# A change to a kernel

A Trainium2 kernel in raw Bass. Each change is traced through the code before it is run; then its result is given, and at the end why.

## The inputs

From the reference program:

~~~python
kernel_name = 'mk_seq_postln_d1_jaxref_r4_6d01df'
~~~

The reference program's inputs, by name, type and shape:

~~~text
L0_attn_x: float32 [16, 512, 256]
L0_attn_Wq: float32 [256, 256]
L0_attn_bq: float32 [256]
L0_attn_Wk: float32 [256, 256]
L0_attn_bk: float32 [256]
L0_attn_Wv: float32 [256, 256]
L0_attn_bv: float32 [256]
L0_attn_Wo: float32 [256, 256]
L0_attn_bo: float32 [256]
L0_ffn_wqkv: float32 [2, 256, 1536]
L0_ffn_q_scale: float32 [2, 64]
L0_ffn_k_scale: float32 [2, 64]
L0_ffn_wo: float32 [2, 512, 256]
L0_ffn_ln_g: float32 [2, 256]
L0_ffn_ln_b: float32 [2, 256]
L0_ffn_w1: float32 [2, 256, 1364]
L0_ffn_b1: float32 [2, 1364]
L0_ffn_w2: float32 [2, 682, 256]
L0_ffn_b2: float32 [2, 256]
~~~

## The kernel

This version passes the check below. Parts that the changes do not touch are left out, as marked.

~~~python
from contextlib import ExitStack
import numpy as np
import concourse.bass as bass
from concourse import mybir
F32 = mybir.dt.float32
F32R = mybir.dt.float32r
BF16 = mybir.dt.bfloat16
ACT = mybir.ActivationFunctionType
ALU = mybir.AluOpType
AX = mybir.AxisListType
P = 128
SEQS, SEQ, CH = 16, 512, 256
TILES = SEQ // P
CT = CH // P
# ... lines 15 to 19 left out
def need(engine, sem, value):
    if not (isinstance(value, int) and value <= 0):
        engine.wait_ge(sem, value)
def lagged(n, u, lag, steps):
    return (n, 0, u - lag) if u >= lag else (n - 1, 1, u - lag + steps)
def exists(n):
    return not isinstance(n, int) or 0 <= n < SEQS
def less_at_of(ready_at, u):
    return [(i, 1) for i in range(4) if u == ready_at[i] + 2] + [(i, 0) for i in range(4) if u == ready_at[i] + 1]
def head_attention(nc, ctx, x_in, w, x_out, consts, W0=None, raw=None):
    ident, identr, half = consts["ident"], consts["identr"], consts["minus_half"]
    minus_identb = consts["minus_identb"]
    def sb(name, shape, dtype=F32):
        return ctx.enter_context(nc.sbuf_tensor("a_" + name, shape, dtype))
    def sem(name):
        return ctx.enter_context(nc.semaphore("a_" + name))
    def bank(name, shape=(P, 512)):
# ... lines 37 to 53 left out
    oT = [sb(f"oT{i}", [P, CT, P]) for i in range(2)]
    resid = [sb(f"r{i}", [P, CH]) for i in range(2)]
    stats, carrier, mv = sb("stats", [P, 6]), sb("carrier", [P, 1]), [sb(f"mv{i}", [P, 2]) for i in range(2)]
    vareps, rstd, shift = ([sb(f"{n}{i}", [P, 1]) for i in range(2)] for n in ("ve", "rs", "sh"))
    normed = [sb(f"n{i}", [P, CH]) for i in range(2)]
    S = bank("S", (P, HEADS, P))
# ... lines 60 to 89 left out
    s_oT = sem("oT")
# ... lines 91 to 100 left out
    READY_AT = tuple(at[1] for at in QK_AT)
# ... lines 102 to 118 left out
    def parts_at(u):
        first = [(i, part) for i in range(4) if u == READY_AT[i] + 1 for part in range(2)]
        last = [(i, 2) for i in range(4) if u == READY_AT[i] + 2]
        return first[:1] + last + first[1:]
# ... lines 123 to 130 left out
    def _(sp):
# ... lines 132 to 134 left out
        def load_rows(n, qt):
            need(sp, s_r, TILES * n + qt - 1)
# ... lines 137 to 150 left out
        sp.dma_start(bo_row[:], w["bo"].unsqueeze(0)).then_inc(s_w, 16)
# ... lines 152 to 183 left out
    def _(pool):
        def sum_heads(n, u):
            U = UNITS * n + u
            e = probs[u % NE]
            need(pool, s_zt, 2 * U)
# ... lines 189 to 191 left out
            need(pool, s_z, U - 3)
            nc.gpsimd.tensor_tensor(z4[u % 4][:], z8[:, 0:4], z8[:, 4:8], ALU.add).then_inc(s_zt, 1)
        def normalise(n, u):
            e = probs[u % NE][:, DVE_HEADS:]
            pool.wait_ge(s_zi, UNITS * n + u + 1)
            nc.gpsimd.tensor_tensor(e, e, zinv[u % 2][:].unsqueeze(1).to_broadcast([P, HEADS - DVE_HEADS, P]),
                                    ALU.mult).then_inc(s_pp, 1)
        def rstd_of(n, qt):
            m = TILES * n + qt
            pool.wait_ge(s_st, 3 * m + 3)
            need(pool, s_n, m - 1)
# ... lines 203 to 218 left out
    def _(act):
        def evacuate_xT(n):
            for ct in range(CT):
                act.wait_ge(s_pt, 8 * n + ct + 1)
                nc.scalar.activation(xT[:, ct], B[ct][:], ACT.Copy).then_inc(s_xT, 1)
# ... lines 224 to 235 left out
        def normalise_rows(nn, qt):
            m = TILES * nn + qt
            act.wait_ge(s_sh, m + 1)
            need(act, s_out[qt % 2], 16 * (2 * nn + qt // 2))
            nc.scalar.activation(normed[qt % 2][:], resid[qt % 2][:], ACT.Identity, bias=shift[qt % 2][:, 0:1],
                                 scale=rstd[qt % 2][:, 0:1]).then_inc(s_n, 1)
        def one(n, par, r):
            for u in units_of(n):
                if exists(n):
                    U = UNITS * n + u
                    need(act, s_av, U - NE + 1)
                    for b in range(4):
                        hs = slice(4 * b, 4 * b + 4)
# ... lines 249 to 256 left out
                if uu % TILES == TILES - 1 and exists(nn):
                    qt = uu // TILES
                    act.wait_ge(s_av, UNITS * nn + uu + 1)
                    need(act, s_Y, TILES * nn + qt - 1)
                    nc.scalar.activation(oT[qt % 2][:], O[:, 0:CT], ACT.Copy).then_inc(s_oT, 1)
# ... lines 262 to 268 left out
    def _(dve):
        def evacuate_v(n, par, j):
            need(dve, s_av, UNITS * (n - 1))
# ... lines 272 to 274 left out
            for e in range(2):
                last = nc.vector.tensor_tensor(
                    v_pad[par][:, 2 * j:2 * j + 2, :, 48 * e:48 * e + HDIM], src[:, :, :, e],
                    bias[:, :, e].unsqueeze(1).to_broadcast([P, 2, HEADS // 2, HDIM]), ALU.add)
# ... lines 279 to 290 left out
        def one(n, par, r):
            for u in units_of(n):
                if exists(n):
                    U = UNITS * n + u
                    dve.wait_ge(s_S, U + 1)
                    need(dve, s_sub, 4 * U - 4)
# ... lines 297 to 301 left out
                if exists(nn):
# ... lines 303 to 306 left out
                    need(dve, s_av, U)
                    no, _, uo = lagged(n, u, 4, UNITS)
                    if uo % TILES == TILES - 1 and exists(no):
                        dve.wait_ge(s_oT, TILES * no + uo // TILES + 1)
                    nc.vector.reciprocal(ZI, Z).then_inc(s_zr, 1)
                if residual_now:
# ... lines 313 to 315 left out
                    need(dve, s_n, TILES * nr + qt - 1)
                    nc.vector.tensor_tensor(resid[qt % 2][:], Y, x_res[qt % 2][:], ALU.add).then_inc(s_r, 1)
                if exists(nn):
                    dve.wait_ge(s_zr, U + 1)
                    need(dve, s_pp, U - 1)
                    nc.vector.tensor_copy(zinv[uu % 2][:], ZI).then_inc(s_zi, 1)
                    e = probs[uu % NE][:, :DVE_HEADS]
                    nc.vector.tensor_tensor(e, e, ZI.unsqueeze(1).to_broadcast([P, DVE_HEADS, P]),
                                            ALU.mult).then_inc(s_p, 1)
                nn, back, uu = lagged(n, u, 8, UNITS)
                if uu % TILES == TILES - 1 and exists(nn):
# ... lines 327 to 329 left out
                    need(dve, s_n, m - 1)
                    nc.vector.tensor_scalar(shift[qt % 2][:], mv[qt % 2][:, 0:1], rstd[qt % 2][:, 0:1], -1.0,
                                            ALU.mult, ALU.mult).then_inc(s_sh, 1)
# ... lines 333 to 350 left out
    def _(pe):
        def piece_free(n, piece):
            if piece < 2:
                need(pe, s_vv, 2 * n - 1 + piece)
# ... lines 355 to 358 left out
        def transpose_x(n):
            for ct in range(CT):
                piece_free(n, ct)
                for t in range(TILES):
                    last = nc.tensor.transpose(B[ct][:, t * P:(t + 1) * P], x_tok[:, t, ct * P:(ct + 1) * P], ident[:])
                last.then_inc(s_pt, 1)
        def project_qk(n, i, k):
# ... lines 366 to 370 left out
            last = nc.tensor.matmul(B[ot][:], (wq, wk)[which][:, k, ot * P:(ot + 1) * P], xT[:, k],
                                    start=(k == 0), stop=(k == CT - 1), skip_group_check=True)
            if k == CT - 1:
                last.then_inc(s_pt, 1)
        def less_part(n, i, part):
            which, ot = divmod(i, CT)
            pe.wait_ge(s_part, part_count(n, i, part))
            nc.tensor.matmul(B[ot][:], minus_identb[:], parts[which][:, part, ot], start=False, stop=True,
                             skip_group_check=True).then_inc(s_less, 1)
        def project_v(n, tile, k):
# ... lines 381 to 383 left out
            last = nc.tensor.matmul(B[j][:, t * CH:(t + 1) * CH], xT[:, k, tile * P:(tile + 1) * P], wv[:, k],
                                    start=(k == 0), stop=(k == CT - 1), skip_group_check=True)
            if t == 1 and k == CT - 1:
                last.then_inc(s_pt, 1)
        def output(n, uu):
            qt = uu // TILES
            m = TILES * n + qt
            pe.wait_ge(s_oT, m + 1)
            nc.tensor.matmul(Y, ones_b[:], bo_rows[:], start=True, stop=False, skip_group_check=True)
            for k in range(CT):
                last = nc.tensor.matmul(Y, oT[qt % 2][:, k], wo[:, k], start=False, stop=(k == CT - 1),
                                        skip_group_check=True)
            last.then_inc(s_Y, 1)
        def scores_bank(n, par, r, u, b):
# ... lines 398 to 403 left out
            need(pe, s_exp, 4 * U - 3 + b)
# ... lines 405 to 410 left out
        def less_max(U, u):
            pe.wait_ge(s_nm, U + 1)
            for b in range(4):
                nc.tensor.matmul(S[:, 4 * b:4 * b + 4], identr[:],
                                 negmax[u % 2][:].unsqueeze(1).to_broadcast([P, 4, P]),
                                 start=False, stop=True, skip_group_check=True).then_inc(s_sub, 1)
        def times_v(nn, uu, pn, part):
            qt, kt = uu // TILES, uu % TILES
            t, e = divmod(part, 2)
            if part == 0:
                if kt == 0:
                    need(pe, s_oT, TILES * nn + qt)
# ... lines 423 to 427 left out
            for g in range(4):
                last = nc.tensor.matmul(
                    O[32 * g:32 * g + 32, t], v_pad[pn][:, kt, 4 * t + g, 32 * e:32 * e + 32],
                    probs[uu % NE][:, JH * t + 2 * g + e], start=(kt == 0 and t == 0 and e == 0),
                    stop=(kt == TILES - 1 and e == 1 and t == 1), tile_position=(0, 32 * g),
                    skip_group_check=True)
            if part == 3:
                last.then_inc(s_av, 1)
        def sum_z(nn, uu):
            U = UNITS * nn + uu
            need(pe, s_zr, U)
            pe.wait_ge(s_zt, 2 * U + 2)
            for j in range(4):
                last = nc.tensor.matmul(Z, ident[:], z4[uu % 4][:, j], start=(j == 0), stop=(j == 3),
                                        skip_group_check=True)
# ... lines 443 to 500 left out
def make_constants(nc, ctx):
    def sb(name, shape, dtype=F32):
        return ctx.enter_context(nc.sbuf_tensor("c_" + name, shape, dtype))
    c = {"ident": sb("ident", [P, P]), "identr": sb("identr", [P, P], F32R),
# ... lines 505 to 507 left out
    with nc.Block() as block:
        @block.gpsimd
        def _(pool):
            nc.gpsimd.memset(c["minus_half"][:], -0.5).then_inc(s_i, 1)
            nc.gpsimd.memset(c["ident"][:], 0.0).then_inc(s_i, 1)
            pool.wait_ge(s_i, 2)
            nc.gpsimd.affine_select(out=c["ident"][:], in_=c["ident"][:], compare_op=ALU.not_equal, fill=1.0, base=0,
                                    pattern=[[-1, P]], channel_multiplier=1).then_inc(s_i, 1)
        @block.vector
        def _(dve):
            dve.wait_ge(s_i, 3)
            nc.vector.tensor_copy(c["identr"][:], c["ident"][:]).then_inc(s_i, 1)
            nc.vector.tensor_copy(c["identb"][:], c["ident"][:]).then_inc(s_i, 1)
            nc.vector.tensor_scalar(c["minus_identb"][:], c["ident"][:], -1.0, None, ALU.mult).then_inc(s_i, 1)
# ... lines 522 to 524 left out
LHEADS, LDIM = 8, 64
INNER = LHEADS * LDIM
HID = int(CH * 4 * 2 / 3)
CHUNKS = -(-HID // P)
HC = -(-HID // CHUNKS)
LAST = HID - (CHUNKS - 1) * HC
ALL_SEQS = LAYERS * SEQS
ALL_TILES = ALL_SEQS * TILES
MASKED = -1e30
PAIRS = INNER // P
IH = INNER // P
def layer_of(n):
    return n // SEQS
def load_layer(nc, ctx, tag):
    def sb(name, shape, dtype=F32):
        return ctx.enter_context(nc.sbuf_tensor(f"w{tag}_" + name, shape, dtype))
    return {"o": sb("o", [P, IH, CH]), "w2": sb("w2", [P, CHUNKS, CH]),
# ... lines 542 to 545 left out
    name, layer = SPLITS[j]
# ... lines 547 to 559 left out
def layers(nc, ctx, x_a, x_b, y_out, w, W, raw, consts):
    ident, half, identb = consts["ident"], consts["minus_half"], consts["identb"]
    def sb(name, shape, dtype=F32):
        return ctx.enter_context(nc.sbuf_tensor("b_" + name, shape, dtype))
    def sem(name):
        return ctx.enter_context(nc.semaphore("b_" + name))
    def bank(name, shape=(P, 512)):
        return ctx.enter_context(nc.psum_tensor("b_" + name, list(shape), F32))
    x_tok = [sb(f"x{i}", [P, TILES, CH]) for i in range(2)]
    x2 = [sb(f"x2{i}", [P, TILES, CH]) for i in range(2)]
    base_tab = sb("base_tab", [P, TILES, 4, LDIM])
    tab = [sb("tab0", [P, TILES, 4, LDIM]), base_tab]
# ... lines 572 to 577 stand in the diff
    w1 = sb("w1", [P, 2, CT, 2 * HID], F32R)
# ... lines 579 to 584 stand in the diff
    ssc = sb("ssc", [P, 2 * LHEADS])
    ln_ss, guess = sb("ln_ss", [P, 2 * LHEADS]), sb("guess", [P, 2 * LHEADS])
    newton, three_halves = sb("newton", [P, 2 * LHEADS]), sb("three_halves", [P, 2 * LHEADS])
    rn = [sb(f"rn{i}", [P, 2 * LHEADS]) for i in range(2)]
    qT = sb("qT", [P, 2, PAIRS, P], F32R)
    kT = sb("kT", [P, 2, PAIRS, 2, P], F32R)
    v = sb("v", [P, TILES, INNER])
    mx = sb("mx", [P, 4])
    nb = [sb(f"nb{i}", [P, 4]) for i in range(2)]
    probs = [sb(f"p{i}", [P, 4, 2 * P]) for i in range(2)]
# ... lines 595 to 601 stand in the diff
    mv, ve, rstd, shift = ([sb(f"{n}{i}", [P, 2]) for i in range(2)] for n in ("mv", "ve", "rstd", "shift"))
    hn = sb("hn", [P, CH])
    hnT = sb("hnT", [P, 2, CT, SEQ], F32R)
    hnT32 = sb("hnT32", [P, CT, P])
    a_sb = [sb(f"a{i}", [P, CHUNKS, 2 * P]) for i in range(2)]
    g_sb = [sb(f"g{i}", [P, CHUNKS, 2 * P]) for i in range(2)]
    xo = [sb(f"xo{i}", [P, 2, CH]) for i in range(2)]
    x0 = [sb(f"x0{i}", [P, 2, CH]) for i in range(2)]
    fstats = sb("fstats", [P, 2, 6])
    fmv, fve, frstd = (sb(n, [P, 2, 2]) for n in ("fmv", "fve", "frstd"))
    y = x0
    X = [bank(f"X{i}") for i in range(3)]
    SB = bank("S", (P, 4, 2 * P))
    M = bank("M")
    F = [bank(f"F{i}", (P, 2, 2 * P)) for i in range(2)]
    s_w = sem("weights")
    s_c = sem("constants")
    s_tab = sem("tables")
    s_x = [sem(f"x_loaded{i}") for i in range(2)]
# ... lines 621 to 626 stand in the diff
    s_high, s_split = sem("weights_high"), sem("weights_split")
    s_q, s_k, s_v = sem("q"), sem("k"), sem("v")
    s_sq = sem("squares")
    s_ve = sem("v_evacuated")
    s_rot = sem("rot_products")
    s_ss = sem("sums_of_squares")
    s_qr = sem("q_rotated")
    s_ks = sem("k_sum")
    s_ls = sem("ln_squares")
    s_gs = sem("norms_guessed")
    s_nw = sem("newton_step")
    s_rn = sem("norms")
    s_kr = sem("k_rotated")
    s_qkT = sem("qkT")
    s_qkTe = sem("qkT_evacuated")
    s_qkTl = sem("qkT_low")
    s_S = sem("scores")
    s_mx = sem("row_max")
    s_nb = sem("exp_bias")
    s_pr = sem("probs")
    s_PT = sem("probs_transposed")
# ... lines 648 to 656 stand in the diff
    s_st = sem("ln_stats")
    s_rs = sem("ln_rstd")
    s_lsh = sem("ln_shift")
    s_hn = sem("ln_normed")
    s_F = sem("F")
    s_Fg = sem("F_gate")
    s_Fa = sem("F_value")
    s_ge = sem("gelu")
    s_um = [sem("gated_first"), sem("gated_second")]
    s_w2 = sem("w2")
    s_xo = sem("xo")
    s_fs = sem("final_stats")
# ... lines 669 to 673 left out
    def split_weights(j):
        dst, cols = (wqkv, 3 * INNER) if SPLITS[j][0] == "wqkv" else (w1, 2 * HID)
        return raw[:, :, 0:cols], dst[:, HIGH], dst[:, LOW]
    def split_at(n, w_):
        return {(0, 2): 1, (SEQS - 1, 2): 2, (SEQS, 3): 3}.get((n, w_)) if isinstance(n, int) else None
# ... lines 679 to 683 left out
    def gated(engine, unit, n, w_, t):
# ... lines 685 to 687 left out
        cols = slice(t * P, (t + 1) * P)
        engine.wait_ge(s_ge, 2 * m + h + 1)
        engine.wait_ge(s_Fa, 3 * (TILES * m + 2 * h + 2))
        unit.tensor_tensor(a_sb[h][0:HC, 0:CHUNKS - 1, cols], a_sb[h][0:HC, 0:CHUNKS - 1, cols],
                           g_sb[h][0:HC, 0:CHUNKS - 1, cols], ALU.mult)
        unit.tensor_tensor(a_sb[h][0:LAST, CHUNKS - 1, cols], a_sb[h][0:LAST, CHUNKS - 1, cols],
                           g_sb[h][0:LAST, CHUNKS - 1, cols], ALU.mult).then_inc(s_um[t], 1)
    def tile_exists(t):
        return not isinstance(t, int) or 0 <= t < ALL_TILES
    def seq_exists(n):
        return not isinstance(n, int) or 0 <= n < ALL_SEQS
    def sequences(engine, one):
# ... lines 700 to 703 left out
        for layer, first, end in ((0, 4, SEQS - 2), (1, SEQS + 2, 2 * SEQS - 2)):
            with engine.Fori(0, (end - first) // 2) as i:
                for j in range(2):
                    one(2 * i + (first + j), j, i + first // 2, lambda d: layer)
# ... lines 708 to 712 left out
    def _(sp):
# ... lines 714 to 720 left out
        H = LDIM // 2
        for layer in range(LAYERS):
# ... lines 723 to 728 left out
        def one(n, par, r, layer):
            for w_ in range(TILES):
                T = TILES * n + w_
                j = {(0, 0): 1, (0, 3): 2, (SEQS - 1, 3): 3}.get((n, w_)) if isinstance(n, int) else None
# ... lines 733 to 736 left out
                if tile_exists(T - 1):
# ... lines 738 to 755 left out
                if w_ == (2 if isinstance(n, int) and n == SEQS + 1 else 1) and seq_exists(n + 1) and seq_exists(n):
                    need(sp, s_x2, TILES * n)
                    if isinstance(n, int) and SEQS <= n + 1 <= SEQS + 2:
# ... lines 759 to 764 left out
                        sp.wait_ge(s_stored[h], 16 * m)
                        sp.dma_start(x0[h][:], x_a[bass.ts(m - SEQS, 1), h * 2 * P:(h + 1) * 2 * P, :]
                                     .rearrange("a (t p) c -> p (a t) c", p=P)).then_inc(s_x0[h], 16)
                if isinstance(n, int) and n == ALL_SEQS + 1 and w_ == 2:
                    break
        sequences(sp, one)
        for h in range(2):
            sp.wait_ge(s_stored[h], 16 * ALL_SEQS)
    @block.gpsimd
    def _(pool):
        def rotate(t):
            pool.wait_ge(s_rot, 2 * t + 1)
# ... lines 777 to 782 stand in the diff
            pool.wait_ge(s_nw, 3 * t + 1)
            nc.gpsimd.tensor_tensor(newton[:], newton[:], ssc[:], ALU.mult).then_inc(s_nw, 1)
            pool.wait_ge(s_nw, 3 * t + 2)
            nc.gpsimd.tensor_tensor(newton[:], newton[:], three_halves[:], ALU.add).then_inc(s_nw, 1)
            pool.wait_ge(s_nw, 3 * t + 3)
            need(pool, s_pr, 2 * t - 2)
# ... lines 789 to 800 stand in the diff
            nc.gpsimd.affine_select(out=mask[i][:, 1 - i], in_=mask[i][:, 1 - i], compare_op=ALU.is_ge, fill=MASKED,
                                    base=0, pattern=[[1, P]], channel_multiplier=-1).then_inc(s_c, 1)
        rotate(0)
        norms(0, 0)
# ... lines 805 to 814 stand in the diff
                    rotate(T + 1)
                if tile_exists(T + 1):
                    norms(T + 1, (w_ + 1) % 2)
                if w_ % 2 == 0:
                    h, d, m = finished_half(n, w_)
                    if seq_exists(m) and layer(-d) == LAYERS - 1:
                        j = 2 * (m - SEQS) + h
                        pool.wait_ge(s_fs, 6 * j + 6)
                        nc.gpsimd.tensor_tensor(frstd[:, :, 0], fve[:, :, 0], half[:, 0:2], ALU.pow).then_inc(s_fr, 1)
                if tile_exists(T - 1):
                    p = (w_ + 1) % 2
                    pool.wait_ge(s_st, 4 * (T - 1) + 4)
                    need(pool, s_hn, T - 2)
                    nc.gpsimd.tensor_tensor(rstd[p][:, 0:1], ve[p][:, 0:1], half[:, 0:1], ALU.pow).then_inc(s_rs, 1)
                if w_ % 2 == 0:
                    gated(pool, nc.gpsimd, n, w_, 1)
                if isinstance(n, int) and n == ALL_SEQS + 1 and w_ == 2:
                    break
# ... lines 833 to 846 stand in the diff
                need(act, s_hnl, T - 2)
                for ct in range(CT):
# ... lines 849 to 855 stand in the diff
            for dst, src in ((hn[:, 0:P], x2[par2][:, w2_, 0:P]), (hn[:, P:CH], hs[:, w2_])):
                last = nc.scalar.activation(dst, src, ACT.Identity, bias=shift[p][:, 0:1], scale=rstd[p][:, 0:1])
            last.then_inc(s_hn, 1)
        def squares(t):
            act.wait_ge(s_q, t + 1)
            need(act, s_ss, 2 * t - 1)
            nc.scalar.activation(sq[:, 0], X[0][:], ACT.Square).then_inc(s_sq, 1)
            act.wait_ge(s_k, t + 1)
            nc.scalar.activation(sq[:, 1], X[1][:], ACT.Square).then_inc(s_sq, 1)
        def guess_norms(t):
            act.wait_ge(s_ss, 2 * t + 2)
            nc.scalar.activation(ln_ss[:], ssc[:], ACT.Ln, scale=-2.0).then_inc(s_ls, 1)
            act.wait_ge(s_ls, t + 1)
            need(act, s_rn, t)
            nc.scalar.activation(guess[:], ln_ss[:], ACT.Exp, scale=-0.5).then_inc(s_gs, 1)
        def evacuate_v(t, w_):
            act.wait_ge(s_v, t + 1)
            need(act, s_AV, t - 2)
            nc.scalar.activation(v[:, w_], X[2][:], ACT.Copy).then_inc(s_ve, 1)
        def gate(T, i, w_, layer):
            c = 3 * (w_ % 2) + i
            rows = HC if c < CHUNKS - 1 else LAST
            act.wait_ge(s_F, 3 * (T - TILES) + i + 1)
            nc.scalar.activation(g_sb[w_ // 2][0:rows, c], F[i % 2][0:rows, 1], ACT.Identity,
                                 bias=W[layer(-1)]["b1"][0:rows, 1, c:c + 1]).then_inc(s_Fg, 1)
        def split_high(j):
            need(act, s_raw, 16 * j)
            if j == 2:
                act.wait_ge(s_v, TILES * SEQS)
            if j == 3:
                act.wait_ge(s_F, 3 * TILES * SEQS)
            src, high, _ = split_weights(j)
# ... lines 888 to 895 stand in the diff
        evacuate_v(0, 0)
        def one(n, par, r, layer):
            for w_ in range(TILES):
                T = TILES * n + w_
                p = w_ % 2
                live, feed = tile_exists(T), seq_exists(n - 1)
                if tile_exists(T - 2):
                    layernorm(T - 2, p, (w_ - 2) % TILES, par if w_ >= 2 else 1 - par)
                if live:
                    act.wait_ge(s_qkT, 2 * T + 1)
                    nc.scalar.activation(qT[:, HIGH], X[0][:].rearrange("p (b q) -> p b q", q=P), ACT.Copy).then_inc(s_qkTe, 1)
                    act.wait_ge(s_qkT, 2 * T + 2)
                    nc.scalar.activation(kT[:, HIGH, :, p], X[1][:].rearrange("p (b q) -> p b q", q=P), ACT.Copy
                                         ).then_inc(s_qkTe, 1)
# ... lines 910 to 919 stand in the diff
                    squares(T + 1)
                if live:
                    act.wait_ge(s_PT, 2 * T + 1)
                    evacuate_PT(w_, 0)
                if w_ % 2 == 0:
                    h, d = (1, 2) if w_ == 0 else (0, 1)
                    m = n - d
                    if seq_exists(m):
                        act.wait_ge(s_Fg, 3 * (TILES * m + 2 * h + 2))
# ... lines 929 to 937 stand in the diff
                    exps(T, w_, 1)
                if tile_exists(T + 1):
                    evacuate_v(T + 1, (w_ + 1) % TILES)
                if feed:
                    gate(T, 2, w_, layer)
                if live:
                    act.wait_ge(s_PT, 2 * T + 2)
                    evacuate_PT(w_, 1)
                if split_at(n, w_) is not None:
                    split_high(split_at(n, w_))
                if isinstance(n, int) and n == ALL_SEQS + 1 and w_ == 2:
                    break
        def keys(w_):
            return slice(0, P) if w_ == 0 else slice(0, 2 * P)
        def exps(T, w_, hf):
            act.wait_ge(s_nb, 2 * T + hf + 1)
            for e in range(2):
                for ps in range(2):
                    i, h = 2 * e + ps, 4 * hf + 2 * ps + e
                    last = nc.scalar.activation(probs[hf][:, i, keys(w_)], SB[:, i, keys(w_)], ACT.Exp,
                                                bias=nb[hf][:, i:i + 1], scale=rn[w_ % 2][:, h:h + 1],
                                                accum_out=rs[w_ % 2][:, h:h + 1])
            last.then_inc(s_pr, 1)
        def evacuate_PT(w_, hf):
            nc.scalar.activation(PT[hf][:, :, keys(w_)], SB[:, :, keys(w_)], ACT.Copy).then_inc(s_PTe, 1)
        sequences(act, one)
    @block.vector
    def _(dve):
        def rot_products(t, w_, layer):
            for i in range(2):
                dve.wait_ge(s_sq, 2 * t + i + 1)
                need(dve, s_qkT, 2 * t - 1 + i)
                src = X[i][:].rearrange("p (h d) -> p h d", d=LDIM)
                rows = tab[layer][:, w_]
                cos = rows[:, 2 * i].unsqueeze(1).to_broadcast([P, LHEADS, LDIM])
                sin = rows[:, 2 * i + 1].unsqueeze(1).to_broadcast([P, LHEADS, LDIM])
                H = LDIM // 2
                nc.vector.tensor_tensor(t1[i][:], src, cos, ALU.mult)
                nc.vector.tensor_tensor(t2[i][:, :, 0:H], src[:, :, H:LDIM], sin[:, :, 0:H], ALU.mult)
                nc.vector.tensor_tensor(t2[i][:, :, H:LDIM], src[:, :, 0:H], sin[:, :, H:LDIM], ALU.mult
                                        ).then_inc(s_rot, 1)
            nc.vector.tensor_reduce(out=ss[:].rearrange("p (a h) -> p a h", a=2), in_=sq[:], axis=AX.X, op=ALU.add
                                    ).then_inc(s_ss, 1)
            dve.wait_ge(s_ss, 2 * t + 1)
            need(dve, s_rn, t)
            nc.vector.tensor_scalar(ssc[:], ss[:], 1e-24, -0.5, ALU.max, ALU.mult).then_inc(s_ss, 1)
        def scale_k(t, p):
            dve.wait_ge(s_rn, t + 1)
            nc.vector.tensor_tensor(t1[1][:], t1[1][:], rn[p][:, LHEADS:2 * LHEADS].unsqueeze(2)
                                    .to_broadcast([P, LHEADS, LDIM]), ALU.mult).then_inc(s_kr, 1)
        def low_qkT(T, i, p):
            dst, high = ((qT[:, LOW], qT[:, HIGH]), (kT[:, LOW, :, p], kT[:, HIGH, :, p]))[i]
# ... lines 990 to 992 left out
        def row_max(T, w_, hf):
            cols = slice(0, P) if w_ == 0 else slice(0, 2 * P)
            dve.wait_ge(s_S, 2 * T + hf + 1)
            nc.vector.tensor_reduce(out=mx[:], in_=SB[:, :, cols], axis=AX.X, op=ALU.max).then_inc(s_mx, 1)
            dve.wait_ge(s_mx, 2 * T + hf + 1)
            nc.vector.scalar_tensor_tensor(
                out=nb[hf][:].rearrange("p (e s) -> p e s", e=2), in0=mx[:].rearrange("p (e s) -> p e s", e=2),
                scalar=-1.0, in1=rn[w_ % 2][:, 4 * hf:4 * hf + 4].rearrange("p (s e) -> p e s", e=2),
                op0=ALU.mult, op1=ALU.mult).then_inc(s_nb, 1)
        def value(T, i, w_, layer):
            c = 3 * (w_ % 2) + i
            rows = HC if c < CHUNKS - 1 else LAST
            dve.wait_ge(s_Fg, 3 * (T - TILES) + i + 1)
            nc.vector.tensor_scalar(a_sb[w_ // 2][0:rows, c], F[i % 2][0:rows, 0],
                                    W[layer(-1)]["b1"][0:rows, 0, c:c + 1], None, ALU.add).then_inc(s_Fa, 1)
        def split_low(j):
            dve.wait_ge(s_high, j + 1)
            src, high, low = split_weights(j)
            nc.vector.tensor_tensor(low, src, high, ALU.subtract).then_inc(s_split, 1)
        def low_hT(T, w_):
            p = (w_ + 1) % 2
            dve.wait_ge(s_hTe, T + 2)
            nc.vector.tensor_tensor(hT0[p][:, LOW], X[2][:, 0:P], hT0[p][:, HIGH], ALU.subtract)
            nc.vector.tensor_tensor(hT1[p][:, LOW, 1:P + 1], X[2][:, P:2 * P], hT1[p][:, HIGH, 1:P + 1], ALU.subtract)
# ... lines 1017 to 1023 stand in the diff
        for layer in range(LAYERS):
            need(dve, s_tab, TILES * layer)
            for t in range(TILES):
                nc.vector.tensor_tensor(tab[layer][:, t], base_tab[:, t], srow[layer][:], ALU.mult).then_inc(s_tab, 1)
        dve.wait_ge(s_tab, LAYERS * TILES)
        rot_products(0, 0, 0)
        scale_k(0, 0)
        def one(n, par, r, layer):
            for w_ in range(TILES):
                T = TILES * n + w_
                p = w_ % 2
                live, feed = tile_exists(T), seq_exists(n - 1)
                if tile_exists(T - 2):
                    dve.wait_ge(s_rs, T - 1)
# ... lines 1038 to 1059 stand in the diff
                    n1, w1_ = back(n, w_, 1)
                    p1 = par if w_ >= 1 else 1 - par
                    dve.wait_ge(s_wo, T)
                    nc.vector.tensor_tensor(x2[p1][:, w1_], M[:, 0:CH], x_tok[p1][:, w1_], ALU.add).then_inc(s_x2, 1)
                if finished(n, w_, layer):
                    final_stats(*finished(n, w_, layer))
                if tile_exists(T + 1):
                    rot_products(T + 1, (w_ + 1) % TILES, layer(0 if w_ < 3 else 1))
                if feed:
                    value(T, 1, w_, layer)
                if live:
                    row_max(T, w_, 1)
# ... lines 1072 to 1075 left out
                if tile_exists(T + 1):
# ... lines 1077 to 1079 left out
                if tile_exists(T - 1):
# ... lines 1081 to 1093 left out
                if seq_exists(m):
                    t, pm = w_ % 2, par if d == 2 else 1 - par
                    dve.wait_ge(s_w2, 4 * m + 2 * h + t + 1)
                    if t == 0 and not (isinstance(m, int) and m == 0):
# ... lines 1098 to 1101 left out
                if isinstance(n, int) and n == ALL_SEQS + 1 and w_ == 2:
# ... lines 1103 to 1120 left out
        def final_norm(m, h):
            j = 2 * (m - SEQS) + h
            dve.wait_ge(s_fr, j + 1)
            for t in range(2):
                last = nc.vector.tensor_scalar(y[h][:, t], xo[h][:, t], fmv[:, t, 0:1], frstd[:, t, 0:1],
                                               ALU.subtract, ALU.mult)
            last.then_inc(s_y, 1)
        sequences(dve, one)
    @block.tensor
    def _(pe):
        PART_PAIRS = [(HIGH, HIGH), (HIGH, LOW), (LOW, HIGH)]
        def keys(w_):
# ... lines 1133 to 1140 stand in the diff
                if wn == 0:
                    pe.wait_ge(s_x[pn], x_count(n + 1, pn))
                for ct in range(CT):
                    last = nc.tensor.transpose(X[2][:, ct * P:(ct + 1) * P], x_tok[pn][:, wn, ct * P:(ct + 1) * P], ident[:])
            if tile_exists(T - 2):
                pe.wait_ge(s_hn, T - 1)
                for ct in range(CT):
                    last = nc.tensor.transpose(X[2][:, (2 + ct) * P:(3 + ct) * P], hn[:, ct * P:(ct + 1) * P], ident[:])
            last.then_inc(s_hT, 1)
        counts = {}
        def x_count(n, pn):
            return 16 * (n // 2 + 1) if isinstance(n, int) else counts["next"]
        def projection_ready(t, layer):
            pe.wait_ge(s_hTl, t + 1)
            if isinstance(t, int) and t % (TILES * SEQS) == 0:
                pe.wait_ge(s_split, SPLITS.index(("wqkv", layer)) + 1)
            need(pe, s_qkTl, 2 * t)
        def project(i, signal):
            for k in range(CT):
                for a, b in PART_PAIRS:
                    last = nc.tensor.matmul(X[i][:], hT_of(k, a), wqkv[:, b, k, i * INNER:(i + 1) * INNER],
# ... lines 1162 to 1165 left out
        def hT_of(k, part):
            p = tile_parity["next"]
            return hT0[p][:, part] if k == 0 else hT1[p][:, part, 0:P]
        def scores(T, w_, hf):
            need(pe, s_PTe, 2 * T + hf)
            cols = keys(w_)
            m = mask[w_ % 2][:].rearrange("p a q -> p (a q)")[:, cols]
            for e in range(2):
                nc.tensor.matmul(SB[:, 2 * e:2 * e + 2, cols], identb[:],
                                 m.unsqueeze(1).to_broadcast([P, 2, cols.stop]), start=True, stop=False,
                                 skip_group_check=True)
            if hf == 0:
                pe.wait_ge(s_qkTl, 2 * T + 2)
            for ps in range(2):
                for e in range(2):
                    rows = slice(64 * e, 64 * e + 64)
                    for a, b in PART_PAIRS:
                        last = nc.tensor.matmul(SB[:, 2 * e + ps, cols], qT[rows, a, 2 * hf + ps],
                                                kT[rows, b, 2 * hf + ps].rearrange("p a q -> p (a q)")[:, cols],
                                                start=False, stop=True, skip_group_check=True)
            last.then_inc(s_S, 1)
        def transpose_probs(T, w_, hf):
            pe.wait_ge(s_pr, 2 * T + hf + 1)
            for i in range(4):
                for a in range(1 if w_ == 0 else 2):
                    last = nc.tensor.transpose(SB[:, i, a * P:(a + 1) * P], probs[hf][:, i, a * P:(a + 1) * P], ident[:])
            last.then_inc(s_PT, 1)
# ... lines 1193 to 1206 stand in the diff
            f = 3 * (T - TILES) + i
            c, hf = 3 * (w_ % 2) + i, w_ // 2
            if i == 0:
                if w_ % 2 == 0:
                    pe.wait_ge(s_hnl, T - 2)
                if isinstance(T, int) and T % (TILES * SEQS) == TILES:
                    pe.wait_ge(s_split, SPLITS.index(("w1", layer(-1))) + 1)
                need(pe, s_Fa, f)
            elif i == 1:
                need(pe, s_Fa, f - 2)
                need(pe, s_xo, T - 6)
            else:
                pe.wait_ge(s_Fa, f - 1)
            size = HC if c < CHUNKS - 1 else LAST
            for part in range(2):
                for k in range(CT):
                    col = part * HID + c * HC
                    for a, b in PART_PAIRS:
                        last = nc.tensor.matmul(F[i % 2][0:size, part], w1[:, a, k, col:col + size],
                                                hnT[:, b, k, hf * 2 * P:(hf + 1) * 2 * P],
                                                start=(k == 0 and (a, b) == PART_PAIRS[0]),
# ... lines 1228 to 1234 stand in the diff
        project(0, s_q)
        project(1, s_k)
        project(2, s_v)
        def one(n, par, r, layer):
            for w_ in range(TILES):
                T = TILES * n + w_
                live, feed = tile_exists(T), seq_exists(n - 1)
                counts["next"] = 16 * (r + 1 + par)
                tile_parity["next"] = (w_ + 1) % 2
                if live:
                    pe.wait_ge(s_qr, T + 1)
                    for b in range(PAIRS):
                        last = nc.tensor.transpose(X[0][:, b * P:(b + 1) * P], t1[0][:, 2 * b:2 * b + 2].rearrange("p h d -> p (h d)"), ident[:])
                    last.then_inc(s_qkT, 1)
                    pe.wait_ge(s_kr, T + 1)
                    for b in range(PAIRS):
                        last = nc.tensor.transpose(X[1][:, b * P:(b + 1) * P], t1[1][:, 2 * b:2 * b + 2].rearrange("p h d -> p (h d)"), ident[:])
                    last.then_inc(s_qkT, 1)
                if feed:
                    hidden(T, 0, w_, layer)
                if tile_exists(T + 1) or tile_exists(T - 2):
                    transpose_h(T, n, w_, par)
                if tile_exists(T - 1):
                    n1, w1_ = back(n, w_, 1)
                    times_v(T - 1, w1_, 1)
# ... lines 1260 to 1274 stand in the diff
                    last.then_inc(s_wo, 1)
                if tile_exists(T + 1):
                    project(1, s_k)
                if live:
                    transpose_probs(T, w_, 0)
                if feed:
                    hidden(T, 1, w_, layer)
                if live:
                    scores(T, w_, 1)
                    need(pe, s_x2, T)
                    pe.wait_ge(s_ve, T + 1)
                    times_v(T, w_, 0)
                if tile_exists(T + 1):
# ... lines 1288 to 1291 left out
                if seq_exists(m):
# ... lines 1293 to 1298 left out
                    for c in range(CHUNKS):
                        rows = HC if c < CHUNKS - 1 else LAST + 1
                        last = nc.tensor.matmul(F[1][:, t], a_sb[h][0:rows, c, t * P:(t + 1) * P],
                                                W[layer(-d)]["w2"][0:rows, c], start=(c == 0), stop=(c == CHUNKS - 1))
# ... lines 1303 to 1305 left out
                if isinstance(n, int) and n == ALL_SEQS + 1 and w_ == 2:
                    break
        sequences(pe, one)
def rotary_tables():
    d = np.arange(0, LDIM, 2, dtype=np.float32)
    t = np.arange(SEQ, dtype=np.float32)
    freqs = t[:, None] * (np.float32(1.0) / np.float32(10000.0) ** (d / np.float32(LDIM)))[None, :]
    base = (d + np.float32(0.4 * LDIM)) / np.float32(1.4 * LDIM)
    scale = base[None, :] ** ((t - np.float32(SEQ // 2)) / np.float32(64.0))[:, None]
    cos, sin = np.cos(freqs), np.sin(freqs)
    both = lambda a, b: np.concatenate([a, b], axis=1)
# ... lines 1317 to 1319 left out
def build(nc, w, y_out):
    x_a = nc.dram_tensor("x_after_heads", (SEQS, SEQ, CH), F32).ap()
    x_b = nc.dram_tensor("x_after_layer", (SEQS, SEQ, CH), F32).ap()
    with ExitStack() as ctx:
        consts = make_constants(nc, ctx)
        W0 = load_layer(nc, ctx, 0)
        raw = ctx.enter_context(nc.sbuf_tensor("raw_weights", [P, CT, 3 * INNER], F32))
# ... lines 1327 to 1331 left out
def kernel(**inputs):
# ... lines 1333 to 1340 left out
    def swapped(a):
        return np.concatenate([a[..., LDIM // 2:], a[..., :LDIM // 2]], axis=-1)
# ... lines 1343 to 1362 left out
~~~

## The check

Each version is built for the chip and then run in the instruction-level simulator with its race detector on. The run must end, and the outputs must be finite and agree with the reference within bounds. A version can fail by a data race, a semaphore race, a deadlock, NaN or inf, wrong values, a read of memory that it has not written, or a refusal by the build. The simulator fills memory that was never written with NaN and refuses most reads of bytes that still belong to an earlier tile.

## Change 1, to the kernel above

~~~diff
--- before.py
+++ after.py
@@ -572,6 +572,7 @@
     srow = [sb(f"srow{i}", [P, 4, LDIM]) for i in range(LAYERS)]
     mask = [sb(f"mask{i}", [P, 2, P], BF16) for i in range(2)]
     zero_col = sb("zero_col", [P, 1])
+    one_col = sb("one_col", [P, 1])
     carrier = sb("carrier", [P, 1])
     HIGH, LOW = 0, 1
     wqkv = sb("wqkv", [P, 2, CT, 3 * INNER], F32R)
@@ -579,6 +580,7 @@
     hT0 = [sb(f"hT0{i}", [P, 2, P], F32R) for i in range(2)]
     hT1 = [sb(f"hT1{i}", [P, 2, P + 2], F32R) for i in range(2)]
     sq = sb("sq", [P, 2, LHEADS, LDIM])
+    rwide = sq[:, 1].rearrange("p h d -> p (h d)")
     t1 = [sb(f"t1{i}", [P, LHEADS, LDIM]) for i in range(2)]
     t2 = [sb(f"t2{i}", [P, LHEADS, LDIM]) for i in range(2)]
     ss = sb("ss", [P, 2 * LHEADS])
@@ -595,7 +597,7 @@
     rs = [sb(f"rs{i}", [P, LHEADS]) for i in range(2)]
     rinv = sb("rinv", [P, LHEADS])
     PT = [sb(f"PT{i}", [P, 4, 2 * P]) for i in range(2)]
-    o_n = sb("o_n", [P, INNER])
+    oU = sb("oU", [P, IH, P])
     oT = sb("oT", [P, IH, P])
     hs = sb("hs", [P, TILES, P])
     stats = sb("stats", [P, 2, 6])
@@ -621,6 +623,7 @@
     s_x0 = [sem(f"x0_loaded{i}") for i in range(2)]
     s_hT = sem("hT")
     s_hTe = sem("hT_evacuated")
+    s_hne = sem("hnT_evacuated")
     s_hTl = sem("hT_low")
     s_hnl = sem("hnT_low")
     s_raw = sem("raw_weights")
@@ -648,9 +651,10 @@
     s_PTe = sem("PT_evacuated")
     s_AV = sem("av")
     s_ri = sem("row_sums_inverted")
-    s_on = sem("o_normalised")
-    s_oT = sem("oT")
-    s_oTe = sem("oT_evacuated")
+    s_rw = sem("inverses_widened")
+    s_oU = sem("oU_evacuated")
+    s_R = sem("inverse_sums_spread")
+    s_oTn = sem("oT_normalised")
     s_wo = sem("o_projected")
     s_x2 = sem("x2")
     s_sh = [sem(f"shifted{i}") for i in range(TILES)]
@@ -777,6 +781,11 @@
             nc.gpsimd.tensor_tensor(t1[0][:], t1[0][:], t2[0][:], ALU.add).then_inc(s_qr, 1)
             pool.wait_ge(s_rot, 2 * t + 2)
             nc.gpsimd.tensor_tensor(t1[1][:], t1[1][:], t2[1][:], ALU.add).then_inc(s_ks, 1)
+        def spread_inverses(t):
+            pool.wait_ge(s_ri, t + 1)
+            need(pool, s_R, t)
+            nc.gpsimd.tensor_tensor(sq[:, 1], rinv[:].unsqueeze(2).to_broadcast([P, LHEADS, LDIM]),
+                                    one_col[:].unsqueeze(2).to_broadcast([P, LHEADS, LDIM]), ALU.mult).then_inc(s_rw, 1)
         def norms(t, p):
             pool.wait_ge(s_gs, t + 1)
             nc.gpsimd.tensor_tensor(newton[:], guess[:], guess[:], ALU.mult).then_inc(s_nw, 1)
@@ -789,12 +798,13 @@
             nc.gpsimd.tensor_tensor(rn[p][:], newton[:], guess[:], ALU.mult).then_inc(s_rn, 1)
         nc.gpsimd.memset(zero_col[:], 0.0).then_inc(s_c, 1)
         nc.gpsimd.memset(three_halves[:], 1.5).then_inc(s_c, 1)
+        nc.gpsimd.memset(one_col[:], 1.0).then_inc(s_c, 1)
         for i in range(2):
             nc.gpsimd.memset(hT1[i][:].bitcast(F32), 0.0).then_inc(s_c, 1)
             nc.gpsimd.memset(a_sb[i][:], 1.0).then_inc(s_c, 1)
             nc.gpsimd.memset(mask[i][:], 0.0).then_inc(s_c, 1)
         nc.gpsimd.memset(hs[:], 0.0).then_inc(s_c, 1)
-        pool.wait_ge(s_c, 9)
+        pool.wait_ge(s_c, 10)
         for i in range(2):
             nc.gpsimd.affine_select(out=mask[i][:, i], in_=mask[i][:, i], compare_op=ALU.is_ge, fill=MASKED, base=0,
                                     pattern=[[-1, P]], channel_multiplier=1).then_inc(s_c, 1)
@@ -805,10 +815,12 @@
         def one(n, par, r, layer):
             for w_ in range(TILES):
                 T = TILES * n + w_
+                if tile_exists(T - 1):
+                    spread_inverses(T - 1)
                 if tile_exists(T - 2):
                     slot = (w_ - 2) % TILES
                     cols = slice(slot * P, (slot + 1) * P)
-                    pool.wait_ge(s_hTe, T + 2)
+                    pool.wait_ge(s_hne, T - 1)
                     nc.gpsimd.tensor_tensor(hnT[:, LOW, :, cols], hnT32[:], hnT[:, HIGH, :, cols], ALU.subtract
                                             ).then_inc(s_hnl, 1)
                 if tile_exists(T + 1):
@@ -833,14 +845,16 @@
         sequences(pool, one)
     @block.scalar
     def _(act):
-        def evacuate_hT(T, n, w_, layer):
+        def evacuate_hT(T, w_):
             act.wait_ge(s_hT, T + 2)
             if tile_exists(T + 1):
                 p = (w_ + 1) % 2
                 nc.scalar.activation(hT0[p][:, HIGH], X[2][:, 0:P], ACT.Copy)
                 nc.scalar.activation(hT1[p][:, HIGH, 1:P + 1], X[2][:, P:2 * P], ACT.Copy)
                 last_col = zero_col[:] if (w_ + 1) % TILES == TILES - 1 else X[2][:, 2 * P - 1:2 * P]
-                last = nc.scalar.activation(hT1[1 - p][:, HIGH, 0:1], last_col, ACT.Copy)
+                nc.scalar.activation(hT1[1 - p][:, HIGH, 0:1], last_col, ACT.Copy).then_inc(s_hTe, 1)
+        def evacuate_hnT(T, n, w_, layer):
+            act.wait_ge(s_hT, T + 2)
             if tile_exists(T - 2):
                 n2, w2_ = back(n, w_, 2)
                 W2 = W[layer(0 if w_ >= 2 else -1)]
@@ -849,7 +863,7 @@
                     for dst in (hnT[:, HIGH, ct, w2_ * P:(w2_ + 1) * P], hnT32[:, ct]):
                         last = nc.scalar.activation(dst, X[2][:, (2 + ct) * P:(3 + ct) * P], ACT.Identity,
                                                     bias=W2["ln_b"][:, ct:ct + 1], scale=W2["ln_g"][:, ct:ct + 1])
-            last.then_inc(s_hTe, 1)
+                last.then_inc(s_hne, 1)
         def layernorm(t, p, w2_, par2):
             act.wait_ge(s_lsh, t + 1)
             need(act, s_hT, t + 3)
@@ -888,8 +902,8 @@
             nc.scalar.activation(high, src, ACT.Copy).then_inc(s_high, 1)
         split_high(0)
         act.wait_ge(s_w, WEIGHTS)
-        act.wait_ge(s_c, 13)
-        evacuate_hT(-1, -1, 3, lambda d: 0)
+        act.wait_ge(s_c, 14)
+        evacuate_hT(-1, 3)
         squares(0)
         nc.scalar.preload_act_table_set("natural_log_exp_and_others")
         guess_norms(0)
@@ -910,10 +924,12 @@
                 if feed:
                     gate(T, 0, w_, layer)
                 if tile_exists(T + 1) or tile_exists(T - 2):
-                    evacuate_hT(T, n, w_, layer)
+                    evacuate_hT(T, w_)
                 if tile_exists(T - 1):
-                    act.wait_ge(s_oT, T)
-                    nc.scalar.activation(oT[:], M[:], ACT.Copy).then_inc(s_oTe, 1)
+                    act.wait_ge(s_AV, T)
+                    nc.scalar.activation(oU[:], M[:].rearrange("p (b q) -> p b q", q=P), ACT.Copy).then_inc(s_oU, 1)
+                if tile_exists(T - 2):
+                    evacuate_hnT(T, n, w_, layer)
                 if live:
                     exps(T, w_, 0)
                 if tile_exists(T + 1):
@@ -929,9 +945,10 @@
                         nc.scalar.activation(g_sb[h][0:HC, 0:CHUNKS - 1], g_sb[h][0:HC, 0:CHUNKS - 1], ACT.Gelu)
                         nc.scalar.activation(g_sb[h][0:LAST, CHUNKS - 1], g_sb[h][0:LAST, CHUNKS - 1], ACT.Gelu
                                              ).then_inc(s_ge, 1)
-                        nc.scalar.preload_act_table_set("natural_log_exp_and_others")
                 if feed:
                     gate(T, 1, w_, layer)
+                if w_ % 2 == 0:
+                    nc.scalar.preload_act_table_set("natural_log_exp_and_others")
                 if tile_exists(T + 1):
                     guess_norms(T + 1)
                 if live:
@@ -1017,7 +1034,7 @@
             last_col = zero_col[:] if (w_ + 1) % TILES == TILES - 1 else X[2][:, 2 * P - 1:2 * P]
             nc.vector.tensor_tensor(hT1[1 - p][:, LOW, 0:1], last_col, hT1[1 - p][:, HIGH, 0:1], ALU.subtract
                                     ).then_inc(s_hTl, 1)
-        dve.wait_ge(s_c, 13)
+        dve.wait_ge(s_c, 14)
         split_low(0)
         low_hT(-1, 3)
         dve.wait_ge(s_w, WEIGHTS)
@@ -1038,22 +1055,22 @@
                     need(dve, s_hn, T - 3)
                     nc.vector.tensor_scalar(shift[p][:, 0:1], mv[p][:, 0:1], rstd[p][:, 0:1], -1.0,
                                             ALU.mult, ALU.mult).then_inc(s_lsh, 1)
+                if tile_exists(T - 1):
+                    dve.wait_ge(s_pr, 2 * T)
+                    need(dve, s_rw, T - 1)
+                    nc.vector.reciprocal(rinv[:], rs[1 - p][:]).then_inc(s_ri, 1)
                 if live:
                     low_qkT(T, 0, p)
                 if live:
                     low_qkT(T, 1, p)
                 if feed:
                     value(T, 0, w_, layer)
-                if tile_exists(T - 1):
-                    dve.wait_ge(s_AV, T)
-                    nc.vector.reciprocal(rinv[:], rs[1 - p][:]).then_inc(s_ri, 1)
-                    dve.wait_ge(s_ri, T)
-                    nc.vector.tensor_tensor(o_n[:].rearrange("p (h d) -> p h d", d=LDIM),
-                                            M[:].rearrange("p (h d) -> p h d", d=LDIM),
-                                            rinv[:].unsqueeze(2).to_broadcast([P, LHEADS, LDIM]), ALU.mult
-                                            ).then_inc(s_on, 1)
                 if tile_exists(T + 1):
                     low_hT(T, w_)
+                if tile_exists(T - 1):
+                    dve.wait_ge(s_R, T)
+                    nc.vector.tensor_tensor(oT[:], M[:].rearrange("p (b q) -> p b q", q=P), oU[:], ALU.mult
+                                            ).then_inc(s_oTn, 1)
                 if live:
                     row_max(T, w_, 0)
                 if tile_exists(T - 1):
@@ -1133,8 +1150,9 @@
             return slice(0, P) if w_ == 0 else slice(0, 2 * P)
         def transpose_h(T, n, w_, par):
             need(pe, s_ve, min(T + 1, ALL_TILES) if isinstance(T, int) else T + 1)
-            if not (isinstance(T, int) and T < 0):
-                pe.wait_ge(s_hTe, T + 1)
+            if tile_exists(T - 1):
+                need(pe, s_hTe, T + 1 if not isinstance(T, int) else min(T + 1, ALL_TILES))
+            need(pe, s_hne, T - 2)
             if tile_exists(T + 1):
                 wn = (w_ + 1) % TILES
                 pn = par if w_ < TILES - 1 else 1 - par
@@ -1193,14 +1211,16 @@
         def times_v(t, w_, hf):
             pe.wait_ge(s_PTe, 2 * t + hf + 1)
             slots = 1 if w_ == 0 else 2
-            for e in range(2):
-                for ps in range(2):
-                    i, h = 2 * e + ps, 4 * hf + 2 * ps + e
-                    for a in range(slots):
-                        first = hf == 0 and i == 0 and a == 0
-                        last = nc.tensor.matmul(M[:, h * LDIM:(h + 1) * LDIM], PT[hf][:, i, a * P:(a + 1) * P],
-                                                v[:, w_ if a == w_ % 2 else w_ - 1, h * LDIM:(h + 1) * LDIM], start=first,
-                                                stop=(hf == 1 and i == 3 and a == slots - 1), skip_group_check=True)
+            for ps in range(2):
+                b = 2 * hf + ps
+                for a in range(slots):
+                    for e in range(2):
+                        rows, h = slice(64 * e, 64 * e + 64), 2 * b + e
+                        last = nc.tensor.matmul(M[rows, b * P:(b + 1) * P],
+                                                v[:, w_ if a == w_ % 2 else w_ - 1, h * LDIM:(h + 1) * LDIM],
+                                                PT[hf][:, 2 * e + ps, a * P:(a + 1) * P],
+                                                start=(b == 0 and a == 0), stop=(b == IH - 1 and a == slots - 1),
+                                                tile_position=(0, 64 * e), skip_group_check=True)
             if hf == 1:
                 last.then_inc(s_AV, 1)
         def hidden(T, i, w_, layer):
@@ -1228,7 +1248,7 @@
                                                 stop=(k == CT - 1 and (a, b) == PART_PAIRS[-1]))
             last.then_inc(s_F, 1)
         pe.wait_ge(s_w, WEIGHTS)
-        pe.wait_ge(s_c, 13)
+        pe.wait_ge(s_c, 14)
         tile_parity["next"] = 0
         transpose_h(-1, -1, 3, 1)
         projection_ready(0, 0)
@@ -1260,15 +1280,16 @@
                 if live:
                     scores(T, w_, 0)
                 if tile_exists(T - 1):
-                    pe.wait_ge(s_on, T)
+                    pe.wait_ge(s_rw, T)
+                    pe.wait_ge(s_oU, T)
                     for b in range(IH):
-                        last = nc.tensor.transpose(M[:, b * P:(b + 1) * P], o_n[:, b * P:(b + 1) * P], ident[:])
-                    last.then_inc(s_oT, 1)
+                        last = nc.tensor.transpose(M[:, b * P:(b + 1) * P], rwide[:, b * P:(b + 1) * P], ident[:])
+                    last.then_inc(s_R, 1)
                 if tile_exists(T + 1):
                     projection_ready(T + 1, layer(0 if w_ < 3 else 1))
                     project(0, s_q)
                 if tile_exists(T - 1):
-                    pe.wait_ge(s_oTe, T)
+                    pe.wait_ge(s_oTn, T)
                     wo = W[layer(0 if w_ >= 1 else -1)]["o"]
                     for b in range(IH):
                         last = nc.tensor.matmul(M[:, 0:CH], oT[:, b], wo[:, b], start=(b == 0), stop=(b == IH - 1))
~~~

### Trace

1. Hunks in order.
- `one_col` [P,1] is added, and `rwide` is a view of `sq[:, 1]`. `o_n` becomes `oU` (2048 bytes per partition either way).
- Semaphores `s_hne`, `s_rw`, `s_oU`, `s_R` and `s_oTn` are added. `s_on`, `s_oT` and `s_oTe` go.
- Pool: `spread_inverses`, one more memset, constants 10 and 14, and `s_hnl` work behind `s_hne`.
- Act: `evacuate_hT` is split in two, M is copied to `oU` between the halves, and the table preload moves.
- DVE: the reciprocal comes earlier, and M times `oU` goes to `oT` after `low_hT`.
- PE: waits in `transpose_h`, a transposed `times_v` with `tile_position`, and `rwide` transposes into M.

2. Constants. The memsets are zero_col, three_halves, one_col, two trips of three, and hs, so 10. The affine_selects add 4, giving 14. `one_col` is read only after `pool.wait_ge(s_c, 10)`. Its `unsqueeze(2)` is [P,1,1], broadcast to [P,8,64] with zero steps. All operands of that Pool instruction are SBUF, so Pool may run it.

3. Does `times_v` compute the right thing? Stationary v is [128 keys, 64], moving PT is [128 keys, 128 q], and the output is 64 partitions at 64e, columns b*128. h = 2b+e = 4hf+2ps+e, which matches PT index 2e+ps. `rwide` columns b*128+64e+d hold the inverse for head 2b+e, so after transposition they land on rows 64e+d, the same rows. `oT[:, b]` therefore has the inner index on partitions that `wo[:, b]` expects.

4. Accumulation bits in M. At b=0, a=0, `start` is true for e=0 (quadrants 0, 1) and e=1 (quadrants 2, 3). The Trainium skill's PSUM page says a clear covers the bank times the written quadrants, so neither clears the other. b=1..3 find clear bits and overwrite, and a=1 adds. With w_=0 there is one slot, a=0. hf=0 runs in trip T-1, hf=1 runs in trip T, and nothing printed between them writes M. Column position 64e equals the output start partition.

5. Is `sq[:, 1]` free when Pool writes it? In trip T, Pool waits `s_ri >= T`. DVE reached that reciprocal after the reduce for tile T, which `dve.wait_ge(s_ss, 2 * t + 1)` closed in trip T-1. Previous transposes close by `need(pool, s_R, t)`. PE reads after `s_rw >= T`. Act overwrites it in `squares(T+1)` after `s_k >= T+2`. PE issues that project after `pe.wait_ge(s_oTn, T)`, itself behind `s_R`. At T=0 there is no spread, and at T=1 the values are s_ri 1, s_R 0, s_rw 1. These reuses are ordered.

6. `rinv` and `rs`. `s_pr >= 2T` is both exps of tile T-1, whose parity is 1-p. `need(dve, s_rw, T - 1)` protects `rinv` from an earlier Pool read. Act rewrites that `rs` in trip T+1 only after `s_nb` from a later DVE instruction.

7. M and oU. Act waits `s_AV >= T` and copies. PE waits `s_oU >= T` before transposing over M. DVE waits `s_R >= T`, which carries both M and oU. One PSUM input and one SBUF input are legal. PE waits `s_oTn`, writes M[:, 0:CH], and DVE adds x2 after `s_wo`. The next `oU` write follows `s_AV >= T+1`, issued by PE after `s_oTn >= T`. Ordered.

8. Deadlock? In trip T, PE needs Pool's first action. Pool needs DVE's reciprocal, which needs trip T-1 exps and trip T-1 `s_rw`. Act reaches `oU` after `gate(T, 0)` and `s_hT`, both earlier on PE. DVE waits `s_R` after the `low_qkT` that PE's `scores(T, 0)` needs. No cycle appears. At T=ALL_TILES only the T-1 and T-2 actions remain, and `s_rw` and `s_oU` still reach T.

9. Counts of the split evacuation. `s_hTe` is T+2 after trip T with a prologue 1. `s_hne` first rises at T=2, to T-1=1. PE's `need(pe, s_hne, T - 2)` refers to trip T-1. At T=0 the `s_hTe` wait is skipped, but `need(pe, s_ve, 1)` follows act's prologue evacuation in ScalarE's FIFO, and `projection_ready(0)` covered DVE's reads.

10. Does project(2) overwrite X[2] before the hn half is read? Its surrounding lines are left out, but PE first executes `transpose_probs(T, w_, 0)`, waiting `s_pr >= 2T+1`. Act's `exps(T, w_, 0)` comes after `evacuate_hnT`. That write is held back.

11. Who else touches X[2] during `evacuate_hnT`? Formerly the single `last.then_inc(s_hTe, 1)` came after both halves, so DVE's `dve.wait_ge(s_hTe, T + 2)` in `low_hT` also put all of act's reads of this bank before DVE's. Now the increment sits on the `hT1[1 - p][:, HIGH, 0:1]` copy. With T=2, `s_hTe` reaches 4, and DVE reads `X[2][:, 0:P]`, `X[2][:, P:2 * P]` and a column. Act, after `s_AV >= 2`, reads `X[2][:, (2 + ct) * P:(3 + ct) * P]`. X[2] is (P,512) F32, exactly one 2 KiB bank, and both use all four quadrants.

12. Does some other chain order them? Act before `evacuate_hnT` waits `s_hT >= T+2`, `s_AV >= T` and `s_hnl >= T-2`. The first two come from PE work ahead of `projection_ready(T+1)`, the only printed PE wait on this trip's `s_hTl`, and the third from Pool's trip T-1. None contains DVE's trip T `low_hT`. In the other direction, DVE before `low_hT` waits `s_hTe`, `s_pr >= 2T`, `s_rw >= T-1` and `value`'s `s_Fg`, all before act's hn half. Its next wait, `s_R`, reaches act no further than `s_oU`, also before it. So the pair is unordered in every trip with both T+1 and T-2.

13. Is that a fault? The bytes are disjoint and both are reads, but the Trainium skill's PSUM page counts ScalarE reads against VectorE reads in one bank and quadrant as a collision, disjoint columns included. Other printed code avoids it: `value` waits `s_Fg` though gate reads the other half of F, and `rot_products` waits `s_sq` though both only read X. On a usual schedule DVE's three short reads may finish while PE is still in `times_v`, so a detector looking only at real overlap could miss this. One following ordering would not.

14. Table preload. It now follows `gate(T, 1)`, whose function is Identity, and precedes `guess_norms` at even w_. Ln and Exp at odd w_ find their set still loaded. No wrong table.

15. Weighing. Values, counts, aliasing of `sq[:, 1]` and progress all hold. The one exposed place is bank X[2], where the split of `s_hTe` removed the order between ScalarE's hn reads and VectorE's `low_hT` reads. It would be met first at T=2. The forecast is a PSUM bank conflict, tempered by the chance that the two reads never overlap in time.

Verdict before the run: it fails with a data race (chance of passing: 40 in 100).

### Result

The version failed with a data race.

~~~text
PsumBankConflict: PSUM bank conflict (core 0): Activation READ(b_X2) and the earlier DVE READ(b_X2) both use PSUM bank 2, partitions 0-31, and nothing orders them: the earlier instruction is DVE instruction #1551 and engine Activation is only synchronized with DVE instructions through #1546.
Prior Instruction I-16943 : DVE TensorTensor out=[dt.float32r@b_hT11_set+131:[[260, 128], [1, 128]]] in=[dt.float32@b_X2_set+128:[[512, 128], [1, 128]], dt.float32r@b_hT11_set+1:[[260, 128], [1, 128]]] op=AluOpType.subtract 
Current Instruction I-13410 : ACT Activation wait:S[b_hT]>=4 out=[dt.float32r@b_hnT_set:[[2048, 128], [1, 128]]] in=[dt.float32@b_X2_set+256:[[512, 128], [1, 128]], dt.float32@w0_b_set:[[2, 128], [1, 1]], dt.float32@w0_g_set:[[2, 128], [1, 1]], 0] func=ActivationFunctionType.Identity 
~~~

## Trying a fix

Steps 11 to 13 found this fault. ScalarE's read of `b_X2` from column 256 in `evacuate_hnT` waits only `b_hT >= 4`, so T=2; DVE #1551 is `low_hT`'s subtraction from column 128, while ScalarE knows DVE only through #1546. `evacuate_hnT` must first wait for that trip's `s_hTl`, T+2, wherever tile T+1 exists.

~~~diff
--- before.py
+++ after.py
@@ -855,4 +855,6 @@
                 nc.scalar.activation(hT1[1 - p][:, HIGH, 0:1], last_col, ACT.Copy).then_inc(s_hTe, 1)
         def evacuate_hnT(T, n, w_, layer):
+            if tile_exists(T + 1):
+                act.wait_ge(s_hTl, T + 2)
             act.wait_ge(s_hT, T + 2)
             if tile_exists(T - 2):
~~~

The prologue raises `s_hTl` to 1 and trip T raises it to T+2, after the last X[2] read of `low_hT`; the next `low_hT` waits for a later `s_hTe`. Printed DVE waits before `low_hT` need only ScalarE work before `evacuate_hnT`, so no cycle appears. The final trips skip the wait with the missing increment. The remaining risk is a left-out wait in `low_qkT` or a second fault in the new M and `rwide` path. Chance of passing: 85 in 100.

The patched version passed the check.

The run confirms that ordering ScalarE's hn reads behind `low_hT` ends the reported conflict; the patched version was not run on a chip. It cures the fault and gives up the overlap of those copies with `low_hT`. The feared wait in `low_qkT` caused no deadlock.

## Why change 1 failed

Two engines may not access one PSUM bank and quadrant unordered, reads included; the Trainium skill's PSUM page states this. In the kernel before the change, one `last.then_inc(s_hTe, 1)` stood after both halves, so DVE read only after Activation had finished.

A chip is exposed too. The page records ScalarE and VectorE reads in disjoint columns raising PSUM_COLLISION, mostly with wrong data. Whether these two overlap in time on a chip was not run.

The trace in hindsight. The forecast was right. Step 11, completed by step 12, decided it.

Step 11 is false in "`X[2][:, P:2 * P]` and a column". At T=2, w_=2, so (w_ + 1) % TILES is 3 and `last_col` is `zero_col[:]`. DVE makes two reads of X[2] there, and step 13's "three short reads" is likewise two in that trip. The pair named by the message is unaffected.

Step 13's doubt about "a detector looking only at real overlap" is settled: the message reports missing ordering.

Step 8 is false in "only the T-1 and T-2 actions remain". At T=ALL_TILES, n is ALL_SEQS, so `feed` still holds and `hidden`, `gate` and `value` still run; the counts of `s_rw` and `s_oU` are unaffected.

Step 12 does not list every printed wait: Act also waits `s_lsh >= T-1` in `layernorm`, raised by DVE before `low_hT`, and DVE also waits `s_rs >= T-1`, raised in Pool's trip T-1. Neither orders the pair.

Step 10 places `project(2)` inside left-out lines. Steps 8 and 12 pass over the left-out body of `low_qkT`; the patched version, which makes ScalarE wait for `low_hT` behind it, ran to the end.

To carry over. When a completion increment is moved ahead of some accesses to a PSUM bank, list every waiter on it and check that those accesses are still ordered against the other engine's accesses to that bank and quadrant, even when both only read disjoint columns.
